# Spacing out the row gathers on the GpSimd queue in the edge-MLP loop with a scratch fill after each indirect DMA

A Trainium2 kernel in raw Bass, reviewed for correctness before it was run.

## The reference

~~~python
import numpy as np
import jax
import jax.numpy as jnp
def _softmax(x, axis=-1):
    return jax.nn.softmax(x, axis=axis)
def _gelu(x):
    return jax.nn.gelu(x, approximate=True)
def _silu(x):
    return jax.nn.silu(x)
def _sigmoid(x):
    return jax.nn.sigmoid(x)
def _layernorm(x, axis=-1, eps=1e-05):
    m = jnp.mean(x, axis=axis, keepdims=True)
    v = jnp.var(x, axis=axis, keepdims=True)
    return (x - m) / jnp.sqrt(v + eps)
def _scatter_add(tgt, idx, src, axis=0):
    return tgt.at[idx].add(src)
def _segment_sum(src, seg, n):
    return jax.ops.segment_sum(src, seg, n)
kernel_name = 'mk_gnn_preln_d2_gnn_r8_5e7029'
def setup_inputs(seed: int=0):
    np.random.seed(seed)
    _w = jnp.asarray
    def _rec_inputs():
        import jax
        import jax.numpy as jnp
        _gk = jax.random.key(seed)
        x = -0.0001006 + 1 * jax.random.normal(jax.random.fold_in(_gk, 1), (12500, 48), jnp.float32)
        src = jax.random.randint(jax.random.fold_in(_gk, 2), (400000,), 0, 12500, jnp.int32)
        dst = jax.random.randint(jax.random.fold_in(_gk, 3), (400000,), 0, 12500, jnp.int32)
        _o = jnp.argsort(dst, stable=True)
        src = src[_o]
        dst = dst[_o]
        edge_attr_16 = 0.000196303 + 1.00016 * jax.random.normal(jax.random.fold_in(_gk, 11), (400000, 16), jnp.float32)
        return (x, src, dst, edge_attr_16)
    x, src, dst, edge_attr_16 = _rec_inputs()
    def _L0_gnn_setup():
        import jax, jax.numpy as jnp
        import numpy as np
        N_NODES = 12500
        N_EDGES = 200000
        IN_F = 48
        OUT_F = 48
        key = jax.random.key(seed)
        k1, k2, k3, k4 = jax.random.split(key, 4)
        x = jax.random.normal(k1, (N_NODES, IN_F), dtype=jnp.float32)
        edge_index = jax.random.randint(k2, (2, N_EDGES), 0, N_NODES, dtype=jnp.int32)
        bound = 1.0 / np.sqrt(IN_F)
        W = jax.random.uniform(k3, (OUT_F, IN_F), minval=-bound, maxval=bound, dtype=jnp.float32)
        b = jax.random.uniform(k4, (OUT_F,), minval=-bound, maxval=bound, dtype=jnp.float32)
        return {'x': x, 'edge_index': edge_index, 'W': W, 'b': b}
    _L0_gnn_all = _L0_gnn_setup()
    _L0_gnn_in = {k: v for k, v in _L0_gnn_all.items() if k in ('W', 'b')}
    del _L0_gnn_all
    def _L1_gnn_setup():
        import jax, jax.numpy as jnp
        import numpy as np
        N_NODES = 12500
        N_EDGES = 200000
        N_FEAT = 48
        N_EDGE_FEAT = 16
        HIDDEN = 128
        key = jax.random.key(seed)
        ks = jax.random.split(key, 8)
        tot = 2 * N_FEAT + N_EDGE_FEAT
        s1 = 1.0 / np.sqrt(tot)
        s2 = 1.0 / np.sqrt(HIDDEN)
        return {'x': jax.random.normal(ks[0], (N_NODES, N_FEAT), dtype=jnp.float32), 'edge_index': jax.random.randint(ks[1], (2, N_EDGES), 0, N_NODES, dtype=jnp.int64), 'edge_feat': jax.random.normal(ks[2], (N_EDGES, N_EDGE_FEAT), dtype=jnp.float32), 'W1': jax.random.normal(ks[3], (tot, HIDDEN), dtype=jnp.float32) * s1, 'b1': jnp.zeros((HIDDEN,), dtype=jnp.float32), 'W2': jax.random.normal(ks[4], (HIDDEN, HIDDEN), dtype=jnp.float32) * s2, 'b2': jnp.zeros((HIDDEN,), dtype=jnp.float32), 'W3': jax.random.normal(ks[5], (HIDDEN, N_FEAT), dtype=jnp.float32) * s2, 'b3': jnp.zeros((N_FEAT,), dtype=jnp.float32)}
    _L1_gnn_all = _L1_gnn_setup()
    _L1_gnn_in = {k: v for k, v in _L1_gnn_all.items() if k in ('W1', 'b1', 'W2', 'b2', 'W3', 'b3')}
    del _L1_gnn_all
    return {'x': x, 'src': src, 'dst': dst, 'edge_attr_16': edge_attr_16, 'L0_gnn_W': _L0_gnn_in['W'], 'L0_gnn_b': _L0_gnn_in['b'], 'L1_gnn_W1': _L1_gnn_in['W1'], 'L1_gnn_b1': _L1_gnn_in['b1'], 'L1_gnn_W2': _L1_gnn_in['W2'], 'L1_gnn_b2': _L1_gnn_in['b2'], 'L1_gnn_W3': _L1_gnn_in['W3'], 'L1_gnn_b3': _L1_gnn_in['b3']}
def reference(x, src, dst, edge_attr_16, L0_gnn_W, L0_gnn_b, L1_gnn_W1, L1_gnn_b1, L1_gnn_W2, L1_gnn_b2, L1_gnn_W3, L1_gnn_b3):
    import jax
    import jax.numpy as jnp
    def _L0_gnn_ref(x, edge_index, W, b):
        import jax, jax.numpy as jnp
        import numpy as np
        N_NODES = 12500
        N_EDGES = 200000
        IN_F = 48
        OUT_F = 48
        row, col = (edge_index[0], edge_index[1])
        n = x.shape[0]
        deg = jnp.bincount(row, length=n).astype(x.dtype)
        deg_inv_sqrt = jnp.where(deg > 0, jax.lax.rsqrt(jnp.where(deg > 0, deg, 1.0)), 0.0)
        norm = deg_inv_sqrt[row] * deg_inv_sqrt[col]
        msg = norm[:, None] * x[col]
        agg = jax.ops.segment_sum(msg, row, num_segments=n)
        out = agg @ W.T + b
        return jax.nn.relu(out)
    def _L1_gnn_ref(x, edge_index, edge_feat, W1, b1, W2, b2, W3, b3):
        import jax, jax.numpy as jnp
        import numpy as np
        N_NODES = 12500
        N_EDGES = 200000
        N_FEAT = 48
        N_EDGE_FEAT = 16
        HIDDEN = 128
        source = edge_index[0]
        target = edge_index[1]
        edge = jnp.concatenate([x[source], x[target], edge_feat], axis=-1)
        h = jax.nn.relu(edge @ W1 + b1)
        h = jax.nn.relu(h @ W2 + b2)
        message = h @ W3 + b3
        n = x.shape[0]
        msum = jax.ops.segment_sum(message, target, num_segments=n)
        cnt = jax.ops.segment_sum(jnp.ones((target.shape[0],), dtype=x.dtype), target, num_segments=n)
        update = msum / jnp.maximum(cnt, 1.0)[:, None]
        return x + update
    edge_index = jnp.stack([src, dst])
    h = jnp.maximum(_layernorm(x, axis=-1), 0.0)
    x = x + _L0_gnn_ref(h, edge_index, L0_gnn_W, L0_gnn_b)
    h = jnp.maximum(_layernorm(x, axis=-1), 0.0)
    x = x + _L1_gnn_ref(h, edge_index, edge_attr_16, L1_gnn_W1, L1_gnn_b1, L1_gnn_W2, L1_gnn_b2, L1_gnn_W3, L1_gnn_b3)
    return x
_drawn_inputs = setup_inputs
def setup_inputs(seed=0):
    import zlib
    import numpy as np
    out = dict(_drawn_inputs(seed))
    spreads = {'L1_gnn_b1': (0.0, 0.338), 'L1_gnn_b2': (0.0, 0.1), 'L1_gnn_b3': (0.0, 0.1)}
    factors = {'edge_attr_16': 3.114}
    for name, (base, spread) in spreads.items():
        noise = np.random.default_rng([zlib.crc32(name.encode()), seed]).standard_normal(out[name].shape)
        drawn = base * np.exp(spread * noise) if base else spread * noise
        out[name] = jnp.asarray(drawn.astype(out[name].dtype))
    for name, factor in factors.items():
        out[name] = (out[name] * factor).astype(out[name].dtype)
    return out
~~~

## The kernel before

This version passed the check below.

Parts that the change does not touch are left out, as marked.

~~~python
from contextlib import ExitStack
import concourse.bass as bass
from concourse import mybir
P = 128
GROUP = 4
UNROLL = 4
DEPTH = 8
PLANES = 3
SPAN = 32
WIN_TILES = 2
WIN = 11
FOLD = 11
SEG = 1152
ROUND = 12
HALF = SEG // 2
PIECE = HALF // 2
READ = 4
PAD_NODE = 1 << 20
EPS = 1e-5
MOST = 16
STEP = 2.0 ** 9
ALU = mybir.AluOpType
ACT = mybir.ActivationFunctionType
AX = mybir.AxisListType
F32 = mybir.dt.float32
BF16 = mybir.dt.bfloat16
FP8 = mybir.dt.float8e4
U16 = mybir.dt.uint16
FP16 = mybir.dt.float16
I32 = mybir.dt.int32
def divisor(n, most):
    return max(d for d in range(1, most + 1) if n % d == 0)
def paced(eng, steps, body, unroll=UNROLL):
    for s in range(unroll):
        body(s, s)
    with eng.Fori(1, steps // unroll - 1) as r:
        for s in range(unroll):
            body(eng.snap(r * unroll + s), s)
    for s in range(unroll):
        body(steps - unroll + s, s)
def wait_past(eng, sem, value):
    if not isinstance(value, int) or value > 0:
        eng.wait_ge(sem, value)
def lagged(eng, steps, lag, body):
    head = lag + lag % 2
    pairs = max(0, steps - head) // 2
    for k in range(head):
        body(k, k % 2)
    if pairs:
        with eng.Fori(head // 2, head // 2 + pairs) as r:
            for s in range(2):
                body(eng.snap(r * 2 + s), s)
    for k in range(head + 2 * pairs, steps + lag):
        body(k, k % 2)
def sweep(eng, windows, lag, body):
    units = -(-windows // (ROUND * FOLD)) * FOLD
    def built(r):
        return max(0, min(ROUND, windows - r * ROUND))
    def like(r):
        return (built(r), r // FOLD) if built(r) else (0, -1)
    body(0, None, None, built(0), 0, 0)
    for lo, hi in ((1, min(lag, FOLD)), (FOLD, lag)):
        if hi - lo == 1:
            body(lo, None, None, ROUND, 0, lo // FOLD)
        elif hi > lo:
            with eng.Fori(lo, hi) as r:
                body(r, None, None, ROUND, 0, lo // FOLD)
    for sb in range(units // FOLD):
        u = sb * FOLD
        lo = 0
        while lo < FOLD:
            hi = lo + 1
            while 0 < lo and hi < FOLD and like(u + hi + lag) == like(u + lo + lag):
                hi += 1
            n, home = like(u + lo + lag)
            if hi - lo == 1:
                body(u + lo + lag, u + lo, lo, n, sb, home)
            elif n == 0 and lo == 1 and sb == units // FOLD - 1:
                with eng.Fori(0, (hi - lo) // 2) as t:
                    for other in (1, 0):
                        k = eng.snap(t * 2 + (2 - other))
                        body(eng.snap(k + (u + lag)), eng.snap(k + u), k, n, sb, home, 1 + other)
            else:
                with eng.Fori(lo, hi) as k:
                    body(eng.snap(k + (u + lag)), eng.snap(k + u), k, n, sb, home)
# ... lines 86 to 88 left out
def build_gnn(nc, x, src_col, dst_col, dst_row, edge_t, w0_t, b0, w1ab, w1c, b1, w2, b2, w3, b3, out):
    N, F = out.shape
    NB = x.shape[0] // P
    NP = NB * P
    NPP = NP + P
    TP = src_col.shape[1]
    NG = TP // GROUP
    W = GROUP * P
    WH = W // 2
    EF = edge_t.shape[0]
    H = w2.shape[0]
    CB = divisor(NB, 7)
    NK = NB // CB
    HG = divisor(NG, 7)
    CHUNKS = NG // HG
    PARTS = [(NB * n // 4, NB * (n + 1) // 4) for n in range(4)]
    SCANS = (NG - 1).bit_length()
    GP = divisor(NG, P)
    GK = NG // GP
    NW = TP // WIN_TILES
    WK = GK * GROUP // WIN_TILES
    WE = WIN_TILES * P
    ROWS = WIN * FOLD
    BLKS = SEG // P
    OUT_F = PLANES * F
    NS = -(-NW // (ROUND * FOLD))
    NWP = NS * ROUND * FOLD
    LAG = FOLD + 2
    assert FOLD * SEG >= NP and ROWS <= P and NW % 2 == 0 and NW >= LAG * ROUND and BLKS == 9
    assert NG % UNROLL == 0 and NG % DEPTH == 0 and NG >= 3 * DEPTH and H == P
    def dram(name, shape, dt):
        return nc.dram_tensor(name, shape, dt).ap()
    sum_tab = dram("sum_tab", [NPP, F], F32)
    a_tab = [dram(f"a_tab{k}", [NWP // 2 // READ // FOLD, P, FOLD, READ, HALF], U16) for k in range(2)]
    g_tab = dram("g_tab", [NPP, PLANES * F], BF16)
    p_tab = dram("p_tab", [NPP, H], F32)
    q_tab = dram("q_tab", [NPP, PLANES * H], BF16)
    ext_tab = dram("ext_tab", [2, NWP], F32)
# ... lines 127 to 130 left out
    with ExitStack() as whole:
        def sb(name, shape, dt, ctx=whole):
            return ctx.enter_context(nc.sbuf_tensor(name, shape, dt))
        def ps(name, shape, dt, ctx):
            return ctx.enter_context(nc.psum_tensor(name, shape, dt))
        def sem(name, ctx=whole):
            return ctx.enter_context(nc.semaphore(name))
# ... lines 138 to 165 left out
        W_LOADS = 10
# ... lines 167 to 192 left out
        def load_base(eng, q):
            return eng.value_load(sched[0:1, 0, bass.ds(q, 1)], min_val=0, max_val=N - 1)
        def each_extra(eng, offset, body):
            total = eng.value_load(extra_total[0:1, 0:1], min_val=0, max_val=NB * NG)
            with eng.If(total > 0):
                with eng.Fori(0, NG) as q:
                    extra = eng.value_load(sched[0:1, 1, bass.ds(q, 1)], min_val=0, max_val=NB)
                    with eng.If(extra > 0):
                        before = eng.value_load(sched[0:1, 2, bass.ds(q, 1)], min_val=0, max_val=NB * NG)
                        base = load_base(eng, q)
                        with eng.Fori(0, extra) as x:
# ... lines 204 to 209 left out
        def in_group(table, q):
            return table[:, bass.ds(q * GROUP, GROUP)]
        def each_tile(a):
            return [a[:, j * P:(j + 1) * P] for j in range(GROUP)]
# ... lines 214 to 217 left out
        with ExitStack() as ctx:
# ... lines 219 to 225 left out
            NF = NB * F
# ... lines 227 to 293 left out
            GROUPS = ROUND // READ
            PIECES = NWP // 2 // READ // FOLD
            BLANK = [len([q for q in range(FOLD) if ((NS - 1) * FOLD + q) * ROUND + g * READ >= NW]) for g in range(GROUPS)]
            ZEROS = 2 + sum(BLANK) + 2 * FOLD
# ... lines 298 to 301 left out
            def _(sp):
# ... lines 303 to 328 left out
                for g, blank in enumerate(BLANK):
                    lost = blank * WIN
                    for z in range(ROWS - lost, ROWS, WIN):
                        rows = a_tab[1][PIECES - GROUPS + g, z:z + WIN, :, :, :]
                        sp.dma_start(rows.rearrange("r a w e -> (r a) (w e)"), zeros[0:ROWS, 0:READ * HALF].bitcast(U16)
                                      ).then_inc(zeroed, 16)
                sp.wait_ge(const_ready, 1)
                sp.dma_start(g_tab[NP:NPP, :], zero_b[:, 0:PLANES * F]).then_inc(g_saved, 16)
                sp.dma_start(q_tab[NP:NPP, :], zero_b[:, :]).then_inc(g_saved, 16)
                sp.dma_start(p_tab[NP:NPP, :], zero_b[:, 0:2 * H].bitcast(F32)).then_inc(g_saved, 16)
                for n, (a, z) in enumerate(PARTS):
                    sp.wait_ge(g_ready, n + 1)
# ... lines 341 to 345 left out
            def _(act):
# ... lines 347 to 354 left out
                def keep_hist(n, k):
                    act.wait_ge(hot_used, n + 3)
                    act.activation(past_most[k][:, :], hist[k][:, :], ACT.Relu, bias=most_neg[:, 0:1],
                                   accum_out=chunk_most[:, bass.ds(n, 1)]).then_inc(hist_kept, 1)
                    act.copy(hist_got[k][:, :], hist[k][:, :]).then_inc(hist_kept, 1)
                with act.Fori(0, NB // 2) as r:
                    for k in range(2):
                        at = act_in[:, bass.ds(r * 2 + k, 1), :].rearrange("p o f -> p (o f)")
                        act.activation(at, at, ACT.Relu, scale=stat[:, bass.ds(r * 2 + k, 1)]).then_inc(act_ready, 1)
                        keep_hist(r * 2 + k, k)
                if CHUNKS > NB:
# ... lines 366 to 440 left out
            def _(dve):
# ... lines 442 to 494 left out
                def hot_chunk(n, k):
                    dve.wait_ge(hot_used, n + 1)
                    for hots, digit, width in ((hot_lo[k], lo_b, P), (hot_hi[k], hi_b, NB)):
                        shape = [P, HG, width, GROUP]
                        tiles = digit[:, bass.ds(n * HG * GROUP, HG * GROUP)].rearrange("p (g j) -> p g j", j=GROUP)
                        values = digits[:, 0:width, :].unsqueeze(1).to_broadcast(shape)
                        last = dve.tensor_tensor(hots[:, :, :, :], values, tiles.unsqueeze(2).to_broadcast(shape),
# ... lines 502 to 556 left out
        with ExitStack() as life:
            pair_l = [sb(f"pair_l{k}", [P, P, 2 * WIN_TILES], BF16, life) for k in range(3)]
            tile_r = [sb(f"tile_r{k}", [P, HALF], BF16, life) for k in range(4 * WIN_TILES)]
            stage = [sb(f"stage{k}", [P, READ, HALF], U16, life) for k in range(3)]
            a_got = sb("a_got", [P, ROUND, HALF], U16, life)
            gw = sb("gw", [P, 2, ROUND, OUT_F], BF16, life)
            scan = [sb(f"scan{k}", [1, NG], F32, life) for k in range(2)]
            count_f = sb("count_f", [1, NG], F32, life)
            a_ps = ps("a_ps", [P, 4, 512], F32, life)
            out_ps = ps("out_ps", [P, 3, 512], F32, life)
            with ExitStack() as ctx:
                l_ready = sem("l_ready", ctx)
# ... lines 569 to 579 left out
                SHIFT = 5
                TURNS = 2 * ROUND
                PAIRS = ROUND // 2
                SB_WINDOWS = ROUND * FOLD
# ... lines 584 to 586 left out
                GROUPS = ROUND // READ
# ... lines 588 to 590 left out
                def _(pool):
                    link = linker(pool, scans)
                    pool.memset(w1c_sb[:, :], 0.0).then_inc(w1c_zero, 1)
                    for k in range(NS):
                        if k > 1:
                            pool.wait_ge(unit_made, (k - 1) * SB_WINDOWS)
                        for i in range(ROUND):
                            at = k * ROUND + i
                            pool.indirect_dma_start(gw[0:ROWS, k % 2, i, :], None, g_tab,
                                                    bass.IndirectOffsetOnAxis(gw_row[0:ROWS, at:at + 1], 0)
                                                    ).then_inc(gw_loaded[k % 2], 16)
                    link(pool.tensor_copy(count_f[:, :], sched[:, 1, :]))
# ... lines 603 to 612 left out
                def _(sp):
                    def save(r, k, home):
                        sp.wait_ge(kept, r * ROUND + READ * (k + 1))
                        sp.sem_inc(turn, 1)
                        group = home % (NS // 2) * GROUPS + k
                        to = a_runs[home // (NS // 2)][group, bass.ds(r * ROWS - home * (FOLD * ROWS), P), :, :]
                        sp.dma_start(to, stage[k][:, :, :]).then_inc(written[k], 16)
                    def load(u, seg, k, sb_index):
# ... lines 621 to 626 left out
                        group = sb_index % (NS // 2) * GROUPS + k
                        got = a_rows[sb_index // (NS // 2)][group, :, bass.ds(seg, 1), :].rearrange("r o e -> r (o e)")
                        sp.dma_start(a_got[:, READ * k:READ * (k + 1), :].rearrange("r j e -> r (j e)"), got
                                     ).then_inc(a_loaded[k], 16)
# ... lines 631 to 713 left out
                def _(dve):
                    def one_hots_l(r, i):
                        pair = r * PAIRS + i // 2
                        wait_past(dve, built, pair * 2 - 4)
                        shape = [P, P, 2 * WIN_TILES]
                        key = key_l[:, bass.ds(pair * (2 * WIN_TILES), 2 * WIN_TILES)]
                        dve.tensor_tensor(pair_l[i // 2 % 3][:, :, :], rows_b[:, :, :],
                                          key.unsqueeze(1).to_broadcast(shape), ALU.is_equal).then_inc(l_ready, 1)
                    def one_hots_r(r, i):
                        wait_past(dve, built, r * ROUND + (i - 3))
                        dve.sem_inc(turn, 1)
                        for j in range(WIN_TILES):
                            t = (r * ROUND + i) * WIN_TILES + j
                            dve.tensor_scalar(tile_r[i % 4 * WIN_TILES + j][:, :], iota_r[:, :],
                                              key_r[:, bass.ds(t, 1)], key_w[:, bass.ds(t, 1)], ALU.is_equal,
                                              ALU.mult).then_inc(r_ready, 1)
                    def add_out(u, seg, later, tail):
                        for c in range(3):
                            if c == 0:
                                dve.wait_ge(unit_made, u * ROUND + ROUND)
                                dve.sem_inc(turn, 1)
                            at = out_acc[:, bass.ds(seg * BLKS + 3 * c, 3), :]
                            if later:
                                dve.wait_ge(out_added, u * 3 + (c + 1 - 3 * FOLD))
# ... lines 738 to 759 left out
        with ExitStack() as ctx:
# ... lines 761 to 766 left out
            moved = sb("moved", [P, GROUP], F32, ctx)
            rows = sb("rows", [P, GROUP, F], F32, ctx)
            vals = sb("vals", [P, GROUP, F], F32, ctx)
            src_x = sb("src_x", [P, GROUP], I32, ctx)
# ... lines 771 to 774 left out
            hi_xb = sb("hi_xb", [P, GROUP], BF16, ctx)
            idx = sb("idx", [P, GROUP], I32, ctx)
            far = sb("far", [P, GROUP], F32, ctx)
            x_dst = sb("x_dst", [P, GROUP], F32, ctx)
# ... lines 779 to 841 left out
            LOADS = 2
            X_STEPS = 7
            OFFSET = 0
            SUMS = 3
            DEEP = 4
            def live(k):
                return not isinstance(k, int) or 0 <= k < NK
            def blocks(k):
                return bass.ds(k * CB, CB)
            def landed(k, s):
                return (k - s) * 8 + 16
            @block.sync
            def _(sp):
                def extra(e, q, first, x):
                    sp.wait_ge(done, e + 1)
                    sp.sem_inc(x_turns[0], 1)
                    sp.dma_start(g_win[:, :], g_tab[bass.ds(first, P), :]).then_inc(loaded, 16)
                    sp.dma_start(src_x[:, :], in_group(src_col, q)).then_inc(loaded, 16)
                each_extra(sp, OFFSET, extra)
# ... lines 861 to 867 left out
                def turn(k, s):
                    if not isinstance(k, int) or k + 2 < NK:
                        load(k + 2, s)
                    if live(k - DEEP):
                        n, o = k - DEEP, s
                        sp.wait_ge(plane_ready, (n + 1) * PLANES)
                        sp.sem_inc(turns, 1)
                        sp.dma_start(node_view(p_tab)[:, blocks(n), :], p_out[o][:, :, :]).then_inc(stored[o], 16)
                        sp.dma_start(node_view(q_tab)[:, blocks(n), :],
                                     q_out[o][:, :, :, :].rearrange("p b k h -> p b (k h)")).then_inc(stored[o], 16)
# ... lines 878 to 881 left out
            def _(act):
                def extra(e, q, first, x):
                    act.wait_ge(front_made, e + 1)
                    act.copy(hot_t[:, :], t_ps[:, :]).then_inc(hot_t_ready, 1)
                    act.wait_ge(rows_made, e + 1)
                    act.copy(rows[:, :, :], rows_ps[:, :, :]).then_inc(rows_kept, 1)
                    act.wait_ge(comb_made, e + 1)
                    act.copy(vals[:, :, :], comb_ps[:, :, :]).then_inc(vals_ready, 1)
# ... lines 890 to 915 left out
            def _(pe):
                def extra(e, q, first, x):
# ... lines 918 to 935 left out
                    for j in range(GROUP):
                        last = pe.matmul(comb_ps[:, j, :], same[:, j, :], rows[:, j, :], start=True, stop=True)
                    last.then_inc(comb_made, 1)
                each_extra(pe, OFFSET, extra)
# ... lines 940 to 974 left out
            def _(dve):
                def extra(e, q, first, x):
# ... lines 977 to 988 left out
                    dve.tensor_scalar(far[:, :], in_group(key_l, q), float(ROWS), -float(PAD_NODE), ALU.is_lt,
                                      ALU.mult)
                    link(dve.tensor_scalar(x_dst[:, :], in_group(dst_rel, q), block_base[:, bass.ds(x, 1)],
                                           float(SPAN - OFFSET), ALU.subtract, ALU.add))
                    dve.tensor_copy(lo_xb[:, :], lo_x[:, :])
# ... lines 994 to 1002 left out
                    link(dve.scalar_tensor_tensor(moved[:, :], src_xf[:, :], trash[:, 0:1], dup[:, :],
                                                  ALU.subtract, ALU.mult))
                    link(dve.tensor_tensor(idx[:, :], src_xf[:, :], moved[:, :], ALU.subtract))
                    link(dve.tensor_copy(far[:, :], x_dst[:, :]))
                    assert count[0] == X_STEPS
# ... lines 1008 to 1023 left out
                STEPS = 7
# ... lines 1025 to 1071 left out
            def _(pool):
                pool.sem_inc(done, 1)
                def extra(e, q, first, x):
                    pool.wait_ge(vals_ready, e + 1)
                    pool.wait_ge(idx_ready, e + 1)
                    for j in range(GROUP):
                        pool.sem_inc(x_turns[3], 1)
                        pool.indirect_dma_start(sum_tab, bass.IndirectOffsetOnAxis(idx[:, j:j + 1], 0),
                                                vals[:, j, :], None, compute_op=ALU.add).then_inc(scattered, 16)
                        pool.wait_ge(scattered, e * (GROUP * 16) + (j + 1) * 16)
                    pool.sem_inc(done, 1)
                each_extra(pool, OFFSET, extra)
                pool.sem_inc(extras_done, 1)
                def turn(k, s):
                    if live(k - 1):
                        n = k - 1
                        pool.wait_ge(var_ready, n + 1)
                        pool.sem_inc(turns_pool, 1)
                        pool.tensor_tensor(stat[:, blocks(n)], stat[:, blocks(n)], half[:, blocks(n)], ALU.pow
                                           ).then_inc(pow_done, 1)
                    if live(k - 2):
                        n = k - 2
                        pool.wait_ge(h_ready, n + 1)
                        pool.sem_inc(turns_pool, 1)
                        at = x1[:, blocks(n), :]
                        pool.tensor_tensor(at, at, h_blk[s][:, :, :], ALU.add).then_inc(h_kept, 1)
                    if live(k):
                        pool.wait_ge(agg_ready, k + 1)
                        pool.sem_inc(turns_pool, 1)
                        at = out_acc[:, blocks(k), :]
                        pool.tensor_tensor(at, at, at, ALU.subtract).then_inc(acc_clear, 1)
                lagged(pool, NK, DEEP, turn)
                pool.wait_ge(h_kept, NK)
                pool.wait_ge(acc_clear, NK)
        keys.close()
        def edge_part(pe, z1, ef):
            return pe.matmul(z1[:, :], w1c_sb[:, :], ef, start=True, stop=False, skip_group_check=True)
        def src_part(pe, z1, p_rows):
            for j, out_tile in enumerate(each_tile(z1)):
                pe.matmul(out_tile, p_rows[:, j, :], ident_f[:, :], start=False, stop=False, is_transpose=True,
                          skip_group_check=True)
        def second_layer(pe, z2, h1):
            for j, h1_tile in enumerate(each_tile(h1)):
                last = pe.matmul(z2[:, j, :], h1_tile, w2_sb[:, :], start=True, stop=True)
            return last
        def sum_by_node(pe, seg_ps, h2, hot, hot_c):
            nodes = hot.shape[2]
            for j in range(GROUP):
                pe.matmul(seg_ps[:, 0:nodes], h2[:, j, :], hot[:, j, :], start=(j == 0), stop=(j == GROUP - 1))
            for j in range(GROUP):
                last = pe.matmul(seg_ps[0:1, nodes:2 * nodes], ones_b[:, :], hot_c[:, j, :], start=(j == 0),
                                 stop=(j == GROUP - 1))
            return last
        def make_h1(act, h1, z1):
            return act.activation(h1[:, :], z1[:, :], ACT.Relu, bias=b1_col[:, 0:1])
        def make_h2(dve, h2, z2):
            return dve.tensor_tensor(h2[:, :, :], z2[:, :, :], nb2[:, :].unsqueeze(1).to_broadcast([P, GROUP, H]),
                                     ALU.max)
        def add_seg(dve, first, seg_ps, nodes):
            at, count = seg_acc[:, bass.ds(first, nodes)], cnt_acc[0:1, bass.ds(first, nodes)]
            dve.tensor_tensor(at, at, seg_ps[:, 0:nodes], ALU.add)
            return dve.tensor_tensor(count, count, seg_ps[0:1, nodes:2 * nodes], ALU.add)
        def gather(pool, p_rows, idx, landed):
            for j in range(GROUP):
                pool.indirect_dma_start(p_rows[:, j, :], None, p_tab, bass.IndirectOffsetOnAxis(idx[:, j:j + 1], 0)
                                        ).then_inc(landed, 16)
        QR = PLANES * SPAN
        cnt_acc = sb("cnt_acc", [1, NPP], F32)
        with ExitStack() as life:
            PAIRS = DEPTH // 2
            PAIR_LOADS = 3
            idx = [sb(f"idx_d{j}", [P, 2 * GROUP], I32, life) for j in range(PAIRS)]
            rel = [sb(f"rel{j}", [QR, 2 * W], BF16, life) for j in range(PAIRS)]
            ef = [sb(f"ef{j}", [P, 2 * W], F32, life) for j in range(PAIRS)]
            p_got = [sb(f"p_got{s}", [P, GROUP, H], F32, life) for s in range(UNROLL)]
            p_flat = [p[:, :, :].rearrange("p j e -> p (j e)") for p in p_got]
            q_win = [sb(f"q_win{s}", [QR, H], BF16, life) for s in range(DEPTH)]
            q_rows = q_tab.rearrange("n (m h) -> (n m) h", m=PLANES)
            rel_pairs = rel_row.rearrange("(g two) e -> g (two e)", two=2)
            hot = [sb(f"hot_d{s}", [P, GROUP, SPAN], F32, life) for s in range(UNROLL)]
            hot_c = [sb(f"hot_c{s}", [P, GROUP, SPAN], BF16, life) for s in range(UNROLL)]
            hot_t = [sb(f"hot_t_d{k}", [QR, W], BF16, life) for k in range(2)]
            h1 = [sb(f"h1_{k}", [H, W], F32, life) for k in range(2)]
            h2 = [sb(f"h2_{k}", [P, GROUP, H], F32, life) for k in range(2)]
            x_dst = sb("x_dst_d", [P, GROUP], F32, life)
            q_x = sb("q_x", [P, PLANES * H], BF16, life)
            hot_x = p_flat[3][:, 0:W // 2].bitcast(BF16).rearrange("p (j e) -> p j e", j=GROUP)
            hot_xf = p_flat[1][:, 0:W].rearrange("p (j e) -> p j e", j=GROUP)
            hot_xt = p_flat[2][:, 0:W // 2].bitcast(BF16)
            z1 = [ps(f"z1_{k}", [H, W], F32, life) for k in range(2)]
            z2 = [ps(f"z2_{k}", [P, GROUP, H], F32, life) for k in range(2)]
            seg_ps = [ps(f"seg_ps{k}", [H, 2 * SPAN], F32, life) for k in range(2)]
            t_ps = ps("t_ps_d", [P, W], BF16, life)
            seg_x = ps("seg_x", [H, 2 * P], F32, life)
            with ExitStack() as ctx:
                ef_zero = sem("ef_zero", ctx)
                cnt_zero = sem("cnt_zero", ctx)
                pair_loaded = [sem(f"pair_loaded{j}", ctx) for j in range(PAIRS)]
                q_loaded = [sem(f"q_loaded{s}", ctx) for s in range(DEPTH)]
                gathered = [sem(f"gathered{s}", ctx) for s in range(DEPTH)]
                hot_ready = sem("hot_ready_d", ctx)
                hot_c_ready = sem("hot_c_ready", ctx)
                hot_t_ready = sem("hot_t_ready_d", ctx)
                z1_made = sem("z1_made", ctx)
                h1_ready = sem("h1_ready", ctx)
                z2_made = sem("z2_made", ctx)
                h2_ready = sem("h2_ready", ctx)
                seg_made = sem("seg_made", ctx)
                seg_added = sem("seg_added", ctx)
                sp_turns = pool_turns = pe_turns = any_turn
                block = ctx.enter_context(nc.Block())
                def past(q, back):
                    return not isinstance(q, int) or q >= back
                def slot_count(q, s, per):
                    return in_slot(q, s, DEPTH, per)
                def half_of(pair, s):
                    width = pair.shape[1] // 2
                    return pair[:, s % 2 * width:(s % 2 + 1) * width]
                @block.sync
                def _(sp):
                    sp.wait_ge(ef_zero, 1)
                    sp.dma_start(cnt_acc[:, :], zero_b[:, 0:2 * NPP // P].bitcast(F32)).then_inc(cnt_zero, 16)
                    def node_rows(q, s):
                        base = load_base(sp, q)
                        sp.dma_start(q_win[s][:, :], q_rows[bass.ds(base * PLANES, QR), :]).then_inc(q_loaded[s], 16)
                    def step(q, s):
                        if s % 2:
                            return
                        j = s // 2
                        wait_past(sp, z1_made, q - (DEPTH - 2))
                        sp.sem_inc(sp_turns, 1)
                        sp.dma_start(idx[j][:, :], src_col[:, bass.ds(q * GROUP, 2 * GROUP)]).then_inc(pair_loaded[j], 16)
                        pair = q // 2 if isinstance(q, int) else sp.snap(q >> 1)
                        sp.dma_start(rel[j][:, :], rel_pairs[bass.ds(pair, 1), :].to_broadcast([QR, 2 * W])
                                     ).then_inc(pair_loaded[j], 16)
                        sp.dma_start(ef[j][0:EF, :], edge_t[:, bass.ds(q * W, 2 * W)]).then_inc(pair_loaded[j], 16)
                        node_rows(q, s)
                        node_rows(q + 1, s + 1)
                    paced(sp, NG, step, DEPTH)
                @block.gpsimd
                def _(pool):
                    for j in range(PAIRS):
                        last = pool.memset(ef[j][:, :], 0.0)
                    last.then_inc(ef_zero, 1)
                    def step(q, s):
                        pool.wait_ge(pair_loaded[s // 2], slot_count(q, s, 16 * PAIR_LOADS))
                        pool.sem_inc(pool_turns, 1)
                        wait_past(pool, z1_made, q - (UNROLL - 1))
                        pool.sem_inc(pool_turns, 1)
                        gather(pool, p_got[s % UNROLL], half_of(idx[s // 2], s), gathered[s])
                    paced(pool, NG, step, DEPTH)
                @block.scalar
                def _(act):
                    def step(q, s):
                        act.wait_ge(hot_ready, q + 1)
                        wait_past(act, seg_made, q - (UNROLL - 1))
                        act.copy(hot_c[s % UNROLL][:, :, :], hot[s % UNROLL][:, :, :]).then_inc(hot_c_ready, 1)
                        act.wait_ge(z1_made, q + 1)
                        wait_past(act, z2_made, q - 1)
                        make_h1(act, h1[s % 2], z1[s % 2]).then_inc(h1_ready, 1)
                    paced(act, NG, step, DEPTH)
                @block.tensor
                def _(pe):
                    def first(q, s):
                        k = s % 2
                        wait_past(pe, h1_ready, q - 1)
                        pe.sem_inc(pe_turns, 1)
                        pe.wait_ge(pair_loaded[s // 2], slot_count(q, s, 16 * PAIR_LOADS))
                        edge_part(pe, z1[k], half_of(ef[s // 2], s))
                        pe.wait_ge(gathered[s], slot_count(q, s, 16 * GROUP))
                        src_part(pe, z1[k], p_got[s % UNROLL])
                        pe.wait_ge(hot_t_ready, q + 1)
                        pe.sem_inc(pe_turns, 1)
                        pe.wait_ge(q_loaded[s], slot_count(q, s, 16))
                        pe.matmul(z1[k][:, :], q_win[s][:, :], hot_t[k][:, :], start=False, stop=True,
                                  skip_group_check=True).then_inc(z1_made, 1)
                    def second(q, k):
                        pe.wait_ge(h1_ready, q + 1)
                        wait_past(pe, h2_ready, q - 1)
                        second_layer(pe, z2[k], h1[k]).then_inc(z2_made, 1)
                    def segment(q, s):
                        pe.wait_ge(h2_ready, q + 1)
                        pe.sem_inc(pe_turns, 1)
                        pe.wait_ge(hot_c_ready, q + 1)
                        wait_past(pe, seg_added, q - 1)
                        sum_by_node(pe, seg_ps[s % 2], h2[s % 2], hot[s % UNROLL], hot_c[s % UNROLL]).then_inc(seg_made, 1)
                    def step(q, s):
                        first(q, s)
                        if past(q, 1):
                            second(q - 1, (s - 1) % 2)
                        if past(q, 2):
                            segment(q - 2, (s - 2) % UNROLL)
                    paced(pe, NG, step, DEPTH)
                    second(NG - 1, (NG - 1) % 2)
                    segment(NG - 2, (NG - 2) % UNROLL)
                    segment(NG - 1, (NG - 1) % UNROLL)
                @block.vector
                def _(dve):
                    def hots(q, s):
                        dve.wait_ge(pair_loaded[s // 2], slot_count(q, s, 16 * PAIR_LOADS))
                        wait_past(dve, z1_made, q - 1)
                        dve.tensor_scalar(hot_t[s % 2][:, :], half_of(rel[s // 2], s), node_id[0:QR, 0:1], None, ALU.is_equal
                                          ).then_inc(hot_t_ready, 1)
                        wait_past(dve, seg_made, q - (UNROLL - 1))
                        dve.tensor_tensor(hot[s % UNROLL][:, :, :],
                                          iota_b[:, 0:SPAN].unsqueeze(1).to_broadcast([P, GROUP, SPAN]),
                                          in_group(dst_rel, q).unsqueeze(2).to_broadcast([P, GROUP, SPAN]),
                                          ALU.is_equal).then_inc(hot_ready, 1)
                    def keep_h2(q, k):
                        dve.wait_ge(z2_made, q + 1)
                        wait_past(dve, seg_made, q - 1)
                        make_h2(dve, h2[k], z2[k]).then_inc(h2_ready, 1)
                    def add_segment(q, k):
                        if isinstance(q, int) and q == 0:
                            dve.wait_ge(cnt_zero, 16)
                        dve.wait_ge(seg_made, q + 1)
                        wait_past(dve, seg_added, q)
                        add_seg(dve, load_base(dve, q), seg_ps[k], SPAN).then_inc(seg_added, 1)
                    hots(0, 0)
                    def step(q, s):
                        if not isinstance(q, int) or q + 1 < NG:
                            hots(q + 1, (s + 1) % DEPTH)
                        if past(q, 1):
                            keep_h2(q - 1, (s - 1) % 2)
                        if past(q, 2):
# ... lines 1297 to 1301 left out
            with ExitStack() as ctx:
                done = sem("done_d", ctx)
                loaded = sem("xd_loaded", ctx)
                gathered = sem("xd_gathered", ctx)
                x_dst_ready = sem("xd_dst_ready", ctx)
                hot_ready = sem("xd_hot_ready", ctx)
# ... lines 1308 to 1317 left out
                LOADS = 3
                OFFSET = SPAN
                @block.sync
                def _(sp):
                    def extra(e, q, first, x):
                        sp.wait_ge(done, e + 1)
                        sp.sem_inc(turns[0], 1)
                        sp.dma_start(idx[0][:, 0:GROUP], in_group(src_col, q)).then_inc(loaded, 16)
                        sp.dma_start(ef[0][0:EF, 0:W], edge_t[:, bass.ds(q * W, W)]).then_inc(loaded, 16)
                        sp.dma_start(q_x[:, :], q_tab[bass.ds(first, P), :]).then_inc(loaded, 16)
                    each_extra(sp, OFFSET, extra)
                @block.gpsimd
                def _(pool):
                    def extra(e, q, first, x):
                        pool.wait_ge(loaded, (e + 1) * (LOADS * 16))
                        pool.sem_inc(turns[1], 1)
                        gather(pool, p_got[0], idx[0], gathered)
                    each_extra(pool, OFFSET, extra)
                @block.scalar
# ... lines 1337 to 1345 left out
                def _(pe):
                    def extra(e, q, first, x):
# ... lines 1348 to 1351 left out
                        edge_part(pe, z1[0], ef[0][:, 0:W])
                        pe.wait_ge(gathered, (e + 1) * (GROUP * 16))
                        src_part(pe, z1[0], p_got[0])
                        pe.wait_ge(hot_t_ready, e + 1)
                        for m in range(PLANES):
# ... lines 1357 to 1366 left out
                def _(dve):
                    dve.sem_inc(done, 1)
                    def extra(e, q, first, x):
                        dve.wait_ge(done, e + 1)
                        dve.tensor_scalar(x_dst[:, :], in_group(dst_rel, q), block_base[:, bass.ds(x, 1)], None,
                                          ALU.subtract).then_inc(x_dst_ready, 1)
                        dve.wait_ge(x_dst_ready, e + 1)
# ... lines 1374 to 1457 left out
def layout(x, src, dst, edge_attr_16, L0_gnn_W, L0_gnn_b, L1_gnn_W1, L1_gnn_b1, L1_gnn_W2, L1_gnn_b2, L1_gnn_W3,
# ... lines 1459 to 1463 left out
    e, ef = edge_attr_16.shape
    padded = GROUP * UNROLL * -(-e // (P * GROUP * UNROLL))
    more = padded * P - e
    h = L1_gnn_W2.shape[0]
# ... lines 1468 to 1486 left out
def kernel(**inputs):
# ... lines 1488 to 1493 left out
    args = [nc.dram_tensor(f"in_{k}", v.shape, mybir.dt.from_np(v.dtype), kind="ExternalInput").ap()
            for k, v in arrays.items()]
    out = nc.dram_tensor("out_0", inputs["x"].shape, F32, kind="ExternalOutput").ap()
# ... lines 1497 to 1500 left out
~~~

## The change

In the edge phase, GpSimd issues four indirect DMAs back to back for each group of 512 edges, to fetch rows of `p_tab`. The change writes that loop out in place and follows each gather with a `memset` of a 160-column float32 scratch tile, `pause`. The fill holds the GpSimd queue for a short, tunable time (`PAUSE`), so the gathers reach the shared DMA engines less bunched and other loads can slip between them. Gather destinations, index columns and semaphore counts stay as they were.

~~~diff
--- before.py
+++ after.py
@@ -6,8 +6,9 @@
 UNROLL = 4
 DEPTH = 8
 PLANES = 3
 SPAN = 32
+PAUSE = 160
 WIN_TILES = 2
 WIN = 11
 FOLD = 11
 SEG = 1152
@@ -1152,8 +1153,9 @@
             hot_c = [sb(f"hot_c{s}", [P, GROUP, SPAN], BF16, life) for s in range(UNROLL)]
             hot_t = [sb(f"hot_t_d{k}", [QR, W], BF16, life) for k in range(2)]
             h1 = [sb(f"h1_{k}", [H, W], F32, life) for k in range(2)]
             h2 = [sb(f"h2_{k}", [P, GROUP, H], F32, life) for k in range(2)]
+            pause = sb("pause", [P, PAUSE], F32, life)
             x_dst = sb("x_dst_d", [P, GROUP], F32, life)
             q_x = sb("q_x", [P, PLANES * H], BF16, life)
             hot_x = p_flat[3][:, 0:W // 2].bitcast(BF16).rearrange("p (j e) -> p j e", j=GROUP)
             hot_xf = p_flat[1][:, 0:W].rearrange("p (j e) -> p j e", j=GROUP)
@@ -1217,9 +1219,13 @@
                         pool.wait_ge(pair_loaded[s // 2], slot_count(q, s, 16 * PAIR_LOADS))
                         pool.sem_inc(pool_turns, 1)
                         wait_past(pool, z1_made, q - (UNROLL - 1))
                         pool.sem_inc(pool_turns, 1)
-                        gather(pool, p_got[s % UNROLL], half_of(idx[s // 2], s), gathered[s])
+                        rows = half_of(idx[s // 2], s)
+                        for j in range(GROUP):
+                            pool.indirect_dma_start(p_got[s % UNROLL][:, j, :], None, p_tab,
+                                                    bass.IndirectOffsetOnAxis(rows[:, j:j + 1], 0)).then_inc(gathered[s], 16)
+                            pool.memset(pause[:, :], 0.0)
                     paced(pool, NG, step, DEPTH)
                 @block.scalar
                 def _(act):
                     def step(q, s):
~~~

## The check

The check is the build for the chip, then a run in the instruction-level simulator with its race detector on. The run must end, and the outputs must be finite and agree with the reference within bounds. The ways it can end:

A. it passes
B. a data race: two accesses to the same memory (SBUF, PSUM or DRAM) that nothing orders, a PSUM bank conflict among them
C. a semaphore race: a wait that different increments can meet, or an increment or clear that is not ordered with a wait and can change what the wait sees
D. deadlock or hang: instructions wait on each other for ever, whether the build finds the cycle, the simulator stops, or the run times out
E. NaN or inf turns up in an output or on the way
F. wrong values: finite, but they differ from the reference by more than the check allows
G. a read of memory that was never written or still holds another tile's data, or an access out of bounds
H. the build refuses the kernel: no space, an operand or instruction that the hardware rules do not allow, or a check of the builder such as low-precision accumulation
I. the chip stops the program with an error

## The review, before the run

**Gather rewrite.** The removed helper issued one `indirect_dma_start` per `j`, each with `.then_inc(landed, 16)`. The inline loop uses the same destination `p_got[s % UNROLL][:, j, :]`, the same table and the same column `rows[:, j:j + 1]`. It adds 4 × 16 = 64 to `gathered[s]` per step, and PE waits `slot_count(q, s, 16 * GROUP)`, also 64 per use of the slot. Safe.

**Index and destination reuse.** `idx[s // 2]` is still read after `pair_loaded`. `p_got` is still overwritten only after `wait_past(pool, z1_made, q - (UNROLL - 1))`. SP reloads `idx` behind `z1_made`, which follows the gathers through PE. Safe.

**Deadlock.** The memset carries no wait and no increment. It only delays the next `wait_ge` on the same queue, so no new cycle appears. Safe.

**Semaphores.** No count changes, and `pool_turns` is incremented as before. Safe.

**Legality.** `pause[:, :]` is a [128, 160] float32 SBUF tile and GpSimd may memset SBUF. No PSUM is touched and nothing reads the tile. Numerics are unchanged.

**SBUF space.** The tile adds 640 bytes per partition.
- The visible `life` tensors come to about 49 KB: `ef` 16 KB, `rel` 8 KB, `p_got` 8 KB, `h1` and `h2` 8 KB, the rest small.
- `cnt_acc` takes 12672 × 4 = 50.7 KB.
- `out_acc`, inferred as 99 × 144 floats, takes about 57 KB, and `seg_acc` probably overlays it.
- `x1` takes about 19 KB and `sched` about 9 KB. `dst_rel` takes up to 12.5 KB.

That is roughly 197 KB (decimal) before the small constants. The Trainium skill's SBUF page leaves about 208 KiB, or 213 KB. It probably fits, but the full allocation list is not visible.

**`pause` itself, the place that deserves the least trust.** There is one buffer. Each step writes it four times and the loop writes it 4 × 784 = 3136 times. No memset has a `then_inc`, and GpSimd never waits for a previous memset. Every pair of successive writes is therefore a write after write with only program order between them.

The waits between steps do not help. `pair_loaded` comes from SP's DMAs. `z1_made` follows `gathered`, which the DMA engines raise when rows land. Neither says that a memset has completed. The GpSimd page of the Trainium skill says that completion gates whatever waits on the instruction's semaphore and does not hold back the next Pool instruction.

On silicon the overlap is harmless: each core rewrites its own 16 partitions with zeros. The question is whether the detector accepts program order on one engine as ordering for writes.
- **For a race:** the kernel orders same-engine reuse explicitly with `link(...)` and `wait_past(dve, seg_added, q)`. The activation output `past_most[k]`, which appears to be scratch, also has two copies, matching the depth to which the PE handshake seems to order it.
- **Against a race:** PE issues accumulating matmuls into one bank with no semaphore. The `ef` memsets rely on `last.then_inc(ef_zero, 1)`, so in-order completion on GpSimd is accepted. That does not settle whether the next write may start early.

**End of the phase.** The last memset has no completion signal. When `life` closes, its bytes may go to a later tensor, so only the block exit orders that reuse. The node phase ends with `pool.wait_ge(h_kept, NK)` and `pool.wait_ge(acc_clear, NK)`, which suggests the author does not rely on the block exit to finish GpSimd's own work. This is a second path to the same fault.

A `then_inc` on each memset with a wait before the next would close both paths.

Chances: A 0.34, B 0.52, C 0.02, D 0.02, E 0.01, F 0.01, G 0.01, H 0.06, I 0.01.

Forecast: B.

## The result

The version failed with a data race.

~~~text
RaceCondition: Single-core race (core 0)
WRITE(pause) without proper synchronization with prior op WRITE(pause) which is Pool instruction #252, but this WRITE is only synchronized with Pool instructions through #250.
Prior Instruction I-25623 :  PL Memset out=[dt.float32@pause_set:[[160, 128], [1, 160]]] mode=Const constant=0 
Current Instruction I-25627 :  PL Memset out=[dt.float32@pause_set:[[160, 128], [1, 160]]] mode=Const constant=0 
~~~

## The repair

A later version passed the same check. Against the failing version:

~~~diff
--- before.py
+++ after.py
@@ -1168,18 +1168,19 @@
             with ExitStack() as ctx:
                 ef_zero = sem("ef_zero", ctx)
                 cnt_zero = sem("cnt_zero", ctx)
                 pair_loaded = [sem(f"pair_loaded{j}", ctx) for j in range(PAIRS)]
                 q_loaded = [sem(f"q_loaded{s}", ctx) for s in range(DEPTH)]
                 gathered = [sem(f"gathered{s}", ctx) for s in range(DEPTH)]
                 hot_ready = sem("hot_ready_d", ctx)
                 hot_c_ready = sem("hot_c_ready", ctx)
                 hot_t_ready = sem("hot_t_ready_d", ctx)
+                paused = sem("paused", ctx)
                 z1_made = sem("z1_made", ctx)
                 h1_ready = sem("h1_ready", ctx)
                 z2_made = sem("z2_made", ctx)
                 h2_ready = sem("h2_ready", ctx)
                 seg_made = sem("seg_made", ctx)
                 seg_added = sem("seg_added", ctx)
                 sp_turns = pool_turns = pe_turns = any_turn
                 block = ctx.enter_context(nc.Block())
                 def past(q, back):
@@ -1218,19 +1219,20 @@
                     def step(q, s):
                         pool.wait_ge(pair_loaded[s // 2], slot_count(q, s, 16 * PAIR_LOADS))
                         pool.sem_inc(pool_turns, 1)
                         wait_past(pool, z1_made, q - (UNROLL - 1))
                         pool.sem_inc(pool_turns, 1)
                         rows = half_of(idx[s // 2], s)
                         for j in range(GROUP):
                             pool.indirect_dma_start(p_got[s % UNROLL][:, j, :], None, p_tab,
                                                     bass.IndirectOffsetOnAxis(rows[:, j:j + 1], 0)).then_inc(gathered[s], 16)
-                            pool.memset(pause[:, :], 0.0)
+                            wait_past(pool, paused, q * GROUP + j)
+                            pool.memset(pause[:, :], 0.0).then_inc(paused, 1)
                     paced(pool, NG, step, DEPTH)
                 @block.scalar
                 def _(act):
                     def step(q, s):
                         act.wait_ge(hot_ready, q + 1)
                         wait_past(act, seg_made, q - (UNROLL - 1))
                         act.copy(hot_c[s % UNROLL][:, :, :], hot[s % UNROLL][:, :, :]).then_inc(hot_c_ready, 1)
                         act.wait_ge(z1_made, q + 1)
                         wait_past(act, z2_made, q - 1)
~~~

## Which parts matter

Each of these was run through the same check:

- only the part of the repair at lines 1177 to 1177 (from `z1_made = sem("z1_made", ctx)`) of the failing version: failed with a data race, as before

## Why

The fault is one line, `pool.memset(pause[:, :], 0.0)`, run again and again on one buffer. It sits inside `for j in range(GROUP)`, and `paced(pool, NG, step, DEPTH)` runs the step NG times. With 400000 edges padded to 3136 tiles, NG is 784, so the loop makes 784 × 4 = 3136 writes of the same [128, 160] tile.

The memset carries no `then_inc`. No later memset in the loop carries one that could stand for it either, as `last.then_inc(ef_zero, 1)` stands for the `ef` memsets, so each memset is ordered after the previous one only by its place in the GpSimd program. The detector does not accept that as ordering between two writes. The message names exactly this pair: a Pool Memset writes `pause`, the earlier Pool Memset is instruction #252, and the current one "is only synchronized with Pool instructions through #250". Both instructions show the same output pattern, `[[160, 128], [1, 160]]`, so the overlap is total.

The waits already in the step do not supply the missing edge:
- `pair_loaded[s // 2]` is raised by SP's loads.
- `z1_made` is raised by PE. On this path PE waits for `gathered[s]`, which the indirect DMAs raise, not the memsets.
- Both stand at the top of the step, so nothing at all stands between the four memsets of one step except the next gather.
- `pool.sem_inc(pool_turns, 1)` is an increment, and GpSimd does not wait on it here.

The repair has three parts. `paused = sem("paused", ctx)` declares a semaphore. `.then_inc(paused, 1)` on the memset raises it when that memset is done. `wait_past(pool, paused, q * GROUP + j)` stands before the memset.

The count is exact. Before memset number q × 4 + j, exactly q × 4 + j memsets have been issued, each worth 1, so the wait is met only when all of them have completed. For q = 0 and j = 0 the value is 0, and `wait_past` emits nothing. Step 0 then waits for 1, 2 and 3, and step 1 starts with 4. Only GpSimd raises the semaphore, and every wait asks for the full count, so no other increment can meet it.

The run of a part settles the declaration: alone it failed with the same data race. The work is done by the increment and the wait together. The increment alone would give the detector nothing that is waited on (not run). The wait alone would never be met once its value passes 0 (not run).

This cures the fault as the check defines it, because each write now follows the completion of the last. It does not merely hide the access. Rotating several `pause` buffers without a wait would space the conflicting writes further apart and add no wait on a memset; whether the detector would accept that was not run.

The written-out gather loop plays no part. It stays unchanged in the passing version.

The evidence leaves three things open. The message does not say which wait gave the ordering through #250. It does not say which trip the pair belongs to. The passing version still has no wait for the very last memset, so the end of the phase caused no failure in the check. Whether the block exit orders it, or no later write in that run reaches those bytes, is not shown.

## On a chip

Probably no harm: the Trainium skill's GPSIMD Engine Reference says that a Q7 core may start the next Pool instruction while other cores still write the previous one, but each core serves its own 16 partitions. Every memset writes the same zeros to the same partitions, and no code shown reads `pause`, so any order of the memsets leaves the same bytes. This rests on that page and the code; no chip run is shown.

## The review in hindsight

The forecast and the cause are both right. The deciding step was to ask of `pause` what was asked of `idx` and `p_got`, namely what orders each reuse, and to answer from the code: "No memset has a `then_inc`, and GpSimd never waits for a previous memset." The review then checked that `pair_loaded` and `z1_made` come from other producers. It also weighed evidence against a race, the `ef` memsets covered by one `last.then_inc(ef_zero, 1)`, and saw that in-order completion does not settle whether the next write may start early. Those `ef` tiles are separate tensors, so they never tested a repeated write.

One real flaw stands at the end: "A `then_inc` on each memset with a wait before the next would close both paths." A wait before the next memset never covers the last one, which has no next. The passing repair has exactly that form. The "second path to the same fault" thus still has no wait for the last memset in the code shown, and the check passed, so the claim that it was a second failing path was not borne out. Asking who waits for count 3136 would have shown this.

Listing the harmlessness on silicon separately from the detector's view was sound, and kept it from deciding the forecast.

## What to carry to other kernels

A scratch tile that nothing reads is still memory with a writer. When an instruction is added to a loop only for its duration, check what orders its output against the same instruction one trip earlier. Program order on one engine did not satisfy the detector for two writes of one buffer on GpSimd; a completion increment plus a wait for the full count did. Declaring a semaphore orders nothing until an instruction raises it and another waits on it.
